# Attention and expert kernel: new step order within a unit, separate stack semaphores for plain and rotated scores, moved side tiles, output stores and expert-branch waits

A Trainium2 kernel in raw Bass, reviewed for correctness before it was run.

## The reference

~~~python
import numpy as np
import jax
import jax.numpy as jnp
def _softmax(x, axis=-1):
    return jax.nn.softmax(x, axis=axis)
def _gelu(x):
    return jax.nn.gelu(x, approximate=True)
def _silu(x):
    return jax.nn.silu(x)
def _sigmoid(x):
    return jax.nn.sigmoid(x)
def _layernorm(x, axis=-1, eps=1e-05):
    m = jnp.mean(x, axis=axis, keepdims=True)
    v = jnp.var(x, axis=axis, keepdims=True)
    return (x - m) / jnp.sqrt(v + eps)
def _scatter_add(tgt, idx, src, axis=0):
    return tgt.at[idx].add(src)
def _segment_sum(src, seg, n):
    return jax.ops.segment_sum(src, seg, n)
kernel_name = 'mk_seq_preln_d1_jaxref_r4_d279df'
def setup_inputs(seed: int=0):
    np.random.seed(seed)
    _w = jnp.asarray
    def _L0_attn_setup():
        import jax, jax.numpy as jnp
        import numpy as np
        N_HEADS = 16
        def _rope_tables(C, d_head):
            i = jnp.arange(d_head // 2, dtype=jnp.float32)
            theta = jnp.power(10000.0, -2.0 * (i - 1.0) / d_head)
            ang = jnp.arange(C, dtype=jnp.float32)[:, None] * theta[None, :]
            return (jnp.cos(ang), jnp.sin(ang))
        def _rotate(t, cos, sin):
            te, to = (t[..., 0::2], t[..., 1::2])
            re = te * cos - to * sin
            ro = te * sin + to * cos
            return jnp.stack([re, ro], axis=-1).reshape(t.shape)
        key = jax.random.key(seed)
        k1, k2, k3 = jax.random.split(key, 3)
        B, C, D = (2, 512, 256)
        x = jax.random.normal(k1, (B, C, D), dtype=jnp.float32)
        Wqkv = jax.random.normal(k2, (D, 3 * D), dtype=jnp.float32) * 0.02
        Wout = jax.random.normal(k3, (D, D), dtype=jnp.float32) * 0.02
        bout = jnp.zeros((D,), dtype=jnp.float32)
        return {'x': x, 'Wqkv': Wqkv, 'Wout': Wout, 'bout': bout}
    _L0_attn_in = _L0_attn_setup()
    def _L0_ffn_setup():
        import jax, jax.numpy as jnp
        import numpy as np
        D_MODEL = 256
        EXPERT_DIM = 128
        N_EXPERTS = 8
        TOP_K = 2
        def _sq_relu(h):
            return jnp.square(jax.nn.relu(h))
        key = jax.random.key(seed)
        ks = jax.random.split(key, 6)
        s = 0.02
        x = jax.random.normal(ks[0], (2, 512, D_MODEL), dtype=jnp.float32)
        Ws1 = jax.random.normal(ks[1], (D_MODEL, EXPERT_DIM), dtype=jnp.float32) * s
        Ws2 = jax.random.normal(ks[2], (EXPERT_DIM, D_MODEL), dtype=jnp.float32) * s
        W1 = jax.random.normal(ks[3], (N_EXPERTS, D_MODEL, EXPERT_DIM), dtype=jnp.float32) * s
        W2 = jax.random.normal(ks[4], (N_EXPERTS, EXPERT_DIM, D_MODEL), dtype=jnp.float32) * s
        Wr = jax.random.normal(ks[5], (D_MODEL, N_EXPERTS), dtype=jnp.float32) * s
        return {'x': x, 'Ws1': Ws1, 'Ws2': Ws2, 'W1': W1, 'W2': W2, 'Wr': Wr}
    _L0_ffn_in = _L0_ffn_setup()
    _d = {'L0_attn_x': _L0_attn_in['x'], 'L0_attn_Wqkv': _L0_attn_in['Wqkv'], 'L0_attn_Wout': _L0_attn_in['Wout'], 'L0_attn_bout': _L0_attn_in['bout'], 'L0_ffn_Ws1': _L0_ffn_in['Ws1'], 'L0_ffn_Ws2': _L0_ffn_in['Ws2'], 'L0_ffn_W1': _L0_ffn_in['W1'], 'L0_ffn_W2': _L0_ffn_in['W2'], 'L0_ffn_Wr': _L0_ffn_in['Wr']}
    _x0 = _d['L0_attn_x']
    _d['L0_attn_x'] = jax.random.normal(jax.random.fold_in(jax.random.key(seed), 1), (8, 1024, 256), dtype=_x0.dtype)
    del _x0
    return _d
def reference(L0_attn_x, L0_attn_Wqkv, L0_attn_Wout, L0_attn_bout, L0_ffn_Ws1, L0_ffn_Ws2, L0_ffn_W1, L0_ffn_W2, L0_ffn_Wr):
    def _L0_attn_ref(x, Wqkv, Wout, bout):
        import jax, jax.numpy as jnp
        import numpy as np
        N_HEADS = 16
        def _rope_tables(C, d_head):
            i = jnp.arange(d_head // 2, dtype=jnp.float32)
            theta = jnp.power(10000.0, -2.0 * (i - 1.0) / d_head)
            ang = jnp.arange(C, dtype=jnp.float32)[:, None] * theta[None, :]
            return (jnp.cos(ang), jnp.sin(ang))
        def _rotate(t, cos, sin):
            te, to = (t[..., 0::2], t[..., 1::2])
            re = te * cos - to * sin
            ro = te * sin + to * cos
            return jnp.stack([re, ro], axis=-1).reshape(t.shape)
        B, C, D = x.shape
        H = N_HEADS
        dh = D // H
        qkv = x @ Wqkv
        q, k, v = jnp.split(qkv, 3, axis=-1)
        q = q.reshape(B, C, H, dh).transpose(0, 2, 1, 3)
        k = k.reshape(B, C, H, dh).transpose(0, 2, 1, 3)
        v = v.reshape(B, C, H, dh).transpose(0, 2, 1, 3)
        cos, sin = _rope_tables(C, dh)
        q_rot = _rotate(q, cos, sin)
        k_rot = _rotate(k, cos, sin)
        scale = 1.0 / jnp.sqrt(jnp.asarray(dh, dtype=x.dtype))
        num = jnp.exp(jnp.einsum('bhqd,bhkd->bhqk', q_rot, k_rot) * scale)
        den = jnp.sum(jnp.exp(jnp.einsum('bhqd,bhkd->bhqk', q, k) * scale), axis=-1, keepdims=True)
        attn = num / den
        causal = jnp.tril(jnp.ones((C, C), dtype=bool))
        attn = jnp.where(causal[None, None], attn, 0.0)
        y = jnp.einsum('bhqk,bhkd->bhqd', attn, v)
        y = y.transpose(0, 2, 1, 3).reshape(B, C, D)
        return y @ Wout + bout
    def _L0_ffn_ref(x, Ws1, Ws2, W1, W2, Wr):
        import jax, jax.numpy as jnp
        import numpy as np
        D_MODEL = 256
        EXPERT_DIM = 128
        N_EXPERTS = 8
        TOP_K = 2
        def _sq_relu(h):
            return jnp.square(jax.nn.relu(h))
        shape = x.shape
        xf = x.reshape(-1, D_MODEL)
        out_shared = _sq_relu(xf @ Ws1) @ Ws2
        logits = xf @ Wr
        top_vals, top_idx = jax.lax.top_k(logits, TOP_K)
        rw = jax.nn.softmax(top_vals.astype(jnp.float32), axis=-1).astype(x.dtype)
        onehot = jax.nn.one_hot(top_idx, N_EXPERTS, dtype=x.dtype)
        prob = jnp.einsum('tk,tke->te', rw, onehot)
        prob = jnp.trunc(prob)
        h = _sq_relu(jnp.einsum('td,edf->tef', xf, W1))
        y = jnp.einsum('tef,efd->ted', h, W2)
        out_routed = jnp.einsum('ted,te->td', y, prob)
        return (out_shared + out_routed).reshape(shape)
    x = L0_attn_x
    x = x + _L0_attn_ref(_layernorm(x, axis=-1), L0_attn_Wqkv, L0_attn_Wout, L0_attn_bout)
    x = x + _L0_ffn_ref(_layernorm(x, axis=-1), L0_ffn_Ws1, L0_ffn_Ws2, L0_ffn_W1, L0_ffn_W2, L0_ffn_Wr)
    return x
_drawn_inputs = setup_inputs
def setup_inputs(seed=0):
    import zlib
    import numpy as np
    out = dict(_drawn_inputs(seed))
    spreads = {'L0_attn_bout': (0.0, 0.1)}
    factors = {}
    for name, (base, spread) in spreads.items():
        noise = np.random.default_rng([zlib.crc32(name.encode()), seed]).standard_normal(out[name].shape)
        drawn = base * np.exp(spread * noise) if base else spread * noise
        out[name] = jnp.asarray(drawn.astype(out[name].dtype))
    for name, factor in factors.items():
        out[name] = (out[name] * factor).astype(out[name].dtype)
    return out
~~~

## The kernel before

This version passed the check below.

Parts that the change does not touch are left out, as marked.

~~~python
import concourse.bass as bass
from concourse import mybir
from contextlib import ExitStack
import numpy as np
F32 = mybir.dt.float32
BF16 = mybir.dt.bfloat16
I32 = mybir.dt.int32
ALU = mybir.AluOpType
ACT = mybir.ActivationFunctionType
AXIS_X = mybir.AxisListType.X
B, C, D = 8, 1024, 256
H, DH = 16, 16
HG = 4
G = H // HG
P = 128
NB = C // P
KC = D // P
E, F = 8, 128
HALF = C // 2
PARTS, TERMS = 3, 6
ROWS = TERMS * DH
EPS = 1e-5
SCALE = 1.0 / DH ** 0.5
RING = 3
Q_TERMS = (0, 0, 0, 1, 1, 2)
K_TERMS = (0, 1, 2, 0, 1, 0)
FILLS = 2 * 2 * TERMS
CHUNKS = [
    [(0, 0, 0, 512, 512), (1, 0, 1, 512, 512)],
    [(0, 0, 2, 512, 512), (1, 0, 3, 512, 512)],
    [(0, 0, 4, 512, 512), (1, 0, 7, 896, 128), (1, 128, 5, 640, 384)],
    [(0, 0, 0, 0, 512), (1, 0, 6, 768, 256), (1, 256, 2, 256, 256)],
    [(0, 0, 1, 128, 384), (0, 384, 3, 384, 128)],
]
DIAGONALS = {2: [(0, 2, 512), (640, 1, 0)], 3: [(0, 2, 512), (768, 1, 0)], 4: [(0, 2, 384)]}
MASKS = {c: len(d) * HG for c, d in DIAGONALS.items()}
MASKS_UNIT = sum(MASKS.values())
def unit_steps():
    steps, dens = [], [("den", j, i) for j in range(HG) for i in range(NB)]
    for c, count in zip(range(5), (7, 7, 6, 6, 6)):
        steps += [("num", c, j) for j in (range(HG) if c < 4 else range(0, HG, 2))]
        steps += [dens.pop(0) for _ in range(count)]
    return steps
STEPS = unit_steps()
NSTEP = len(STEPS)
LAST_STEP = {c: max(s for s, x in enumerate(STEPS) if x[:2] == ("num", c)) for c in range(5)}
FIRST_DEN = next(s for s, x in enumerate(STEPS) if x[0] == "den")
PIECES = [(0, 0), (0, 1), (1, 0), (1, 1), (2, 0), (2, 1), (2, 2), (3, 1), (3, 0), (3, 2), (4, 0), (4, 1)]
PV_STEPS = [
    (6, 11, 21, 22, 30, 32, 34, 39, 42, 43, 47, 49),
    (8, 10, 16, 22, 32, 33, 36, 39, 42, 43, 47, 49),
    (8, 10, 16, 20, 30, 32, 34, 39, 42, 43, 47, 49),
    (7, 10, 17, 20, 30, 32, 37, 39, 42, 43, 47, 49),
]
PV_AT = [dict(zip(steps, PIECES)) for steps in PV_STEPS]
CHUNK_END = [(0, 1), (1, 1), (2, 2), (3, 2), (4, 1)]
Y_FIRST, Y_LAST = [(0, 0), (3, 0)], [(3, 1), (4, 1)]
TAKE_Y = [42, 41, 40, 41]
LOW_LAG = 3
RECIPROCALS = 27
SIDE = [
    {0: ("v", 0), 4: ("v", 1), 9: ("qk", 0), 13: ("v", 2), 16: ("qk", 1), 19: ("qk", 2), 26: ("qk", 3),
     28: ("v", 3)},
    {0: ("qk", 0), 7: ("qk", 1), 11: ("qk", 2), 18: ("qk", 3), 24: ("norm", 0), 26: ("norm", 1),
     28: ("acc", 0), 29: ("acc", 1), 35: ("acc", 2), 38: ("acc", 3)},
    {0: ("qk", 0), 5: ("t2", 0), 7: ("qk", 1), 8: ("t2", 1), 11: ("qk", 2), 15: ("t2", 2), 17: ("qk", 3),
     19: ("t2", 3), 24: ("route", 0), 25: ("route", 1), 28: ("norm", 0), 31: ("norm", 1), 35: ("acc", 0),
     37: ("acc", 1), 39: ("route", 2), 41: ("acc", 2), 44: ("acc", 3)},
    {0: ("xt", 0), 3: ("xt", 1), 5: ("xt", 2), 8: ("xt", 3), 11: ("qk", 0), 16: ("ffn", 0), 18: ("qk", 1),
     21: ("ffn", 1), 23: ("qk", 2), 28: ("ffn", 2), 31: ("qk", 3), 34: ("ffn", 3), 36: ("ffn", 4),
     38: ("ffn", 5), 41: ("ffn", 6), 45: ("ffn", 7)},
]
IN_TWO = {("v", 0), ("v", 1), ("v", 2), ("v", 3), ("qk", 0), ("qk", 2)}
FFN = [("up", 0), ("up", 1), ("down", 0), ("up", 2), ("down", 1), ("up", 3), ("down", 2), ("down", 3)]
PAIR_OF = {1: 1, 2: 0}
LAST_TILES = [("route", 0), ("ffn", 0), ("ffn", 1), ("route", 1), ("ffn", 2), ("ffn", 3), ("route", 2),
              ("ffn", 4), ("ffn", 5), ("ffn", 6), ("ffn", 7)]
TILES = {"v": 4, "xt": 4, "qk": 4 * G, "norm": 4, "acc": 8, "t2": 4, "route": 3, "ffn": 8, "gen": 12 * E}
STATS2 = (1, 44)
STATS1 = {(1, 47): 0, (2, 7): 1, (2, 11): 2, (2, 14): 3, (2, 48): 4}
COPY = (1, 44)
GAP = (2, 36)
BRANCH = (3, 10)
def runs(kind, g, first, last):
    if first and (kind in ("t2", "route", "ffn") or kind in ("norm", "acc") and PAIR_OF[g] == 1):
        return False
    return not (last and (kind == "xt" or kind == "qk" and g == G - 1))
def block(nc, x, w_qkv, w_out, b_out, ws1, ws2, w1, w2, wr, cos_in, sin_in, out):
    x_v = x.rearrange("b (n p) d -> b p n d", p=P)
    out_v = out.rearrange("b (n p) d -> b p n d", p=P)
    scratch = nc.dram_tensor("qk_parts", (2, PARTS, 2, DH * HG, C), BF16, kind="Internal").ap()
    with ExitStack() as ctx:
        def sb(name, shape, dt=F32):
            return ctx.enter_context(nc.sbuf_tensor(name, shape, dt))
        def ps(name, shape):
            return ctx.enter_context(nc.psum_tensor(name, shape, F32))
        def sem(name):
            return ctx.enter_context(nc.semaphore(name))
        stack = sb("stack", [P, 2, 2, 2, HG * C], BF16)
        probs = sb("probs", [P, 2, HG, C])
        x_in = sb("x_in", [P, NB, D])
        xn = sb("xn", [P, 2, 2, D])
# ... lines 103 to 122 left out
        rot = sb("rot", [P, HALF])
        den = sb("den", [P, 2, NB, HG])
        rden = sb("rden", [P, NB, 2, HG])
        spread = [rest[:, :], rot[:, :]]
        stats = sb("stats", [P, NB, 6])
# ... lines 128 to 135 left out
        top = sb("top", [P, NB, 8])
        gap = sb("gap", [P, NB])
        gap_exp = sb("gap_exp", [P, NB])
        weight = sb("weight", [P, NB])
        prob = sb("prob", [P, NB, E])
        routed = sb("routed", [1, 1])
        routed_i = sb("routed_i", [1, 1], I32)
        gate = sb("gate", [P, 2 * P])
        w1_now = sb("w1_now", [P, KC, F])
        w2_now = sb("w2_now", [P, D])
        scores = ps("scores", [P, RING, 2 * HALF])
        y_ps = ps("y_ps", [P, HALF])
        side = ps("side", [P, HALF])[:, :]
        loaded = sem("loaded")
        tables_loaded = sem("tables_loaded")
        more_loaded = sem("more_loaded")
        consts = sem("consts")
        weights_ready = sem("weights_ready")
        x_loaded = sem("x_loaded")
        plain_sent = sem("plain_sent")
        rot_sent = sem("rot_sent")
        stacked = [sem("stacked0"), sem("stacked1")]
        out_sent = sem("out_sent")
        scores_ready = sem("scores_ready")
        exp_done = sem("exp_done")
        masked = sem("masked")
        chunk_used = sem("chunk_used")
        y_ready = sem("y_ready")
        y_taken = sem("y_taken")
        spread_ready = sem("spread_ready")
        den_used = sem("den_used")
        full = {k: sem(f"{k}_full") for k in TILES}
        taken = {k: sem(f"{k}_taken") for k in TILES}
        xn_ready = sem("xn_ready")
        xn2_ready = sem("xn2_ready")
        raw_ready = sem("raw_ready")
        middle_ready = sem("middle_ready")
        low_ready = sem("low_ready")
        x_acc_used = sem("x_acc_used")
        x_copied = sem("x_copied")
        gap_ready = sem("gap_ready")
        gap_exped = sem("gap_exped")
        weight_ready = sem("weight_ready")
# ... lines 179 to 184 left out
        MORE_LOADS = 13
        held = {e: sem(f"held_{e}") for e in ("sp", "pool", "pe", "dve")}
        def at1(b, per, k):
            return b * per + k + 1
# ... lines 189 to 191 left out
            n %= 2 * RING
            return scores[:, n // 2, n % 2 * HALF:(n % 2 + 1) * HALF]
        def at(b, per, k):
            return b * per + k
        stage = probs[:, 0, 0, 0:KC * 2 * D].rearrange("p (k n) -> p k n", k=KC)
        @program.sync
        def _(sp):
            w_qkv_v = w_qkv.rearrange("(k p) n -> p k n", p=P)
            sp.dma_start(x_in[:, :, :], x_v[0]).then_inc(x_loaded, 16)
            sp.dma_start(stage, w_qkv_v[:, :, 0:2 * D]).then_inc(loaded, 16)
            sp.dma_start(cos_sb[:, :], cos_in).then_inc(tables_loaded, 16)
            sp.dma_start(sin_sb[:, :], sin_in).then_inc(tables_loaded, 16)
            sp.dma_start(w_v[:, :, :], w_qkv_v[:, :, 2 * D:3 * D]).then_inc(more_loaded, 16)
            wo_v = w_out.rearrange("(p a j d) n -> a j d p n", p=2, a=2, j=HG)
            for a in range(2):
                for j in range(HG):
                    sp.dma_start(w_o[32 * j + DH * a:32 * j + DH * (a + 1), :, :], wo_v[a, j]).then_inc(more_loaded, 16)
            sp.dma_start(bias[:, :], b_out.rearrange("(a n) -> a n", a=1).to_broadcast([P, D])).then_inc(more_loaded, 16)
            sp.dma_start(ws1_sb[:, :, :], ws1.rearrange("(k p) f -> p k f", p=P)).then_inc(more_loaded, 16)
            sp.dma_start(ws2_sb[:, :], ws2).then_inc(more_loaded, 16)
            sp.dma_start(wr_sb[:, :, 0:E], wr.rearrange("(k p) e -> p k e", p=P)).then_inc(more_loaded, 16)
            def send_parts(b, g, outs=None):
                parity = g % 2
                if not (isinstance(b, int) and b == 0 and g == 0):
                    sp.wait_ge(stacked[1 - parity], at(b, 2 * FILLS * 16, (g + parity) // 2 * FILLS * 16))
                    sp.sem_inc(held["sp"], 1)
                for half in range(2):
                    for kind, sent in ((0, plain_sent), (1, rot_sent)):
                        sp.wait_ge(low_ready, at(b, 16, 4 * g + 2 * half + kind + 1))
                        sp.sem_inc(held["sp"], 1)
                        sp.dma_start(scratch[kind, :, :, :, half * HALF:(half + 1) * HALF].rearrange("c s r t -> (s r) c t"),
                                     parts[:, kind, :, :]).then_inc(sent, 16)
                        if half == 1:
                            if kind == 0 and not (isinstance(b, int) and b == 0 and g < 2):
                                sp.wait_ge(scores_ready, at(b, G * NSTEP, (g - 1) * NSTEP))
                                sp.sem_inc(held["sp"], 1)
                            fill_stacks(b, g, kind, sent)
                    if outs is not None:
                        send_out(outs, half)
            def fill_stacks(b, g, kind, sent):
                parity = g % 2
                sp.wait_ge(sent, at(b, 8 * 16, 2 * 16 * (g + 1)))
                sp.sem_inc(held["sp"], 1)
                src = scratch[kind].rearrange("c s (d h) t -> c s d (h t)", h=HG)
                for a, terms in enumerate((Q_TERMS, K_TERMS)):
                    for term, part in enumerate(terms):
                        sp.dma_start(stack[term:ROWS:TERMS, parity, kind, a, :], src[part, a]).then_inc(stacked[parity], 16)
            def batch(b, first, last):
                for g in range(G):
                    if g < G - 1:
                        send_parts(b, g + 1)
                    elif not last:
                        send_parts(b + 1, 0, None if first else b - 1)
                    if g == 1 and not last:
                        sp.wait_ge(x_copied, at(b, 1, 1))
                        sp.sem_inc(held["sp"], 1)
                        sp.dma_start(x_in[:, :, :], x_v[b + 1]).then_inc(x_loaded, 16)
                if not first:
                    for pair in range(0 if last else 2, G):
                        send_out(b - 1, pair)
            def send_out(b, g):
                sp.wait_ge(out_ready, at(b, G, g + 1))
                sp.sem_inc(held["sp"], 1)
                sp.dma_start(out_v[b][:, 2 * g:2 * g + 2, :], x_mid[:, 2 * g:2 * g + 2, :]).then_inc(out_sent, 16)
            sp.sem_inc(out_sent, 1)
            send_parts(0, 0)
            batch(0, True, False)
            with sp.Fori(1, B - 1) as b:
                batch(b, False, False)
            batch(B - 1, False, True)
            sp.wait_ge(taken["gen"], at1(B - 1, TILES["gen"], TILES["gen"]))
            for g in range(G):
                send_out(B - 1, g)
            sp.wait_ge(out_sent, at1(B, 16 * G, 0))
        @program.gpsimd
        def _(pool):
            nc.gpsimd.memset(ones[:, :], 1.0).then_inc(consts, 1)
            nc.gpsimd.memset(wr_sb[:, :, E:32], 0.0).then_inc(consts, 1)
            nc.gpsimd.memset(ident[:, :], 0.0).then_inc(consts, 1)
            nc.gpsimd.memset(swap[:, :], 0.0).then_inc(consts, 1)
            nc.gpsimd.memset(v_sb[:, :, :, :, :], 0.0).then_inc(consts, 1)
            pool.wait_ge(consts, 5)
            swap_v = swap[:, :].rearrange("p (u w v) -> p w u v", w=2, v=HG)
            for w in range(2):
                nc.gpsimd.affine_select(out=swap_v[:, w], in_=swap_v[:, w], compare_op=ALU.not_equal, fill=1.0,
                                        base=-HG * (1 - w), pattern=[[-2 * HG, P // (2 * HG)], [-1, HG]],
                                        channel_multiplier=1).then_inc(consts, 1)
            nc.gpsimd.affine_select(out=ident[:, :], in_=ident[:, :], compare_op=ALU.not_equal, fill=1.0, base=0,
                                    pattern=[[-1, P]], channel_multiplier=1).then_inc(consts, 1)
            def mask(b, g, c):
                for j in range(HG):
                    step = LAST_STEP[c] - (HG - 1 - j if c < 4 else 1 - j // 2)
                    pool.wait_ge(exp_done, at(b, G * NSTEP, g * NSTEP + step + 1))
                    pool.sem_inc(held["pool"], 1)
                    for col, n, stride in DIAGONALS[c]:
                        p = probs[:, (5 * g + c) % 2, j, :]
# ... lines 288 to 301 left out
            def load_experts(b):
                pool.wait_ge(routed_ready, at(b, 1, 1))
                pool.sem_inc(held["pool"], 1)
                count = pool.value_load(routed_i[0:1, 0:1], min_val=0, max_val=C)
                with pool.If(count > 0):
                    with pool.Fori(0, E) as e:
                        pool.wait_ge(taken["gen"], at1(b, TILES["gen"], 0) + e * 12)
                        pool.sem_inc(held["pool"], 1)
                        pool.dma_start(w1_now[:, :, :], w1[bass.ds(e, 1)].rearrange("e (k p) f -> p (e k) f", p=P)
                                       ).then_inc(expert_loaded, 16)
                        pool.dma_start(w2_now[:, :], w2[bass.ds(e, 1)].rearrange("e f d -> f (e d)")
                                       ).then_inc(expert_loaded, 16)
                with pool.Else():
                    pool.sem_inc(expert_loaded, 32 * E)
            def batch(b, first, last):
                for g in range(G):
                    for s in range(NSTEP):
                        if (g, s) == COPY:
                            if not first:
                                pool.wait_ge(x_acc_used, at(b, 1, 0))
                            else:
# ... lines 323 to 329 left out
                        kind, t = SIDE[g].get(s - LOW_LAG, ("none", 0))
                        if kind == "qk" and runs("qk", g, first, last):
                            b1, g1 = (b, g + 1) if g < G - 1 else (b + 1, 0)
                            low_part(b1, g1, t)
# ... lines 334 to 390 left out
        def _(pe):
# ... lines 392 to 445 left out
            def xt_tile(b, t, side=side):
                pe.wait_ge(xn_ready, at(b, 4, t + 1))
                for k in range(KC):
                    for i in range(2):
                        mm = nc.tensor.transpose(side[:, (2 * k + i) * P:(2 * k + i + 1) * P], xn[:, t % 2, i, k * P:(k + 1) * P],
                                                 ident[:, :])
                mm.then_inc(full["xt"], 1)
            def qk_tile(b, g, t, k, side=side):
                half = t // 2
                if t % 2 == 0:
                    if t == 0 and k == 0 and g == 0:
                        pe.wait_ge(taken["xt"], at(b, 4, 4))
                    mm = nc.tensor.matmul(side, w_qk[:, k, g, :], xnt[:, k, half * HALF:(half + 1) * HALF],
                                          start=k == 0, stop=k == KC - 1)
                    if k == 0:
                        return
                else:
                    pe.wait_ge(low_ready, at(b, 16, 4 * g + t))
                    for i in range(PARTS):
                        mm = nc.tensor.matmul(side, swap[:, :], parts[:, 0, i, :], start=i == 0, stop=i == PARTS - 1)
                mm.then_inc(full["qk"], 1)
            def norm_tile(b, pair, t, side=side):
                pe.wait_ge(spread_ready, at(b, 4, 2 * pair + t + 1))
                for i in range(NB // 2):
                    mm = nc.tensor.transpose(side[:, i * P:(i + 1) * P], spread[t][:, i * P:(i + 1) * P], ident[:, :])
                mm.then_inc(full["norm"], 1)
            def acc_tile(b, pair, t, side=side):
                if t == 0:
                    pe.wait_ge(taken["norm"], at(b, 4, 2 * pair + 2))
                for i in range(2):
                    mm = nc.tensor.matmul(side[:, i * D:(i + 1) * D], y_sb[:, pair, (2 * t + i) * P:(2 * t + i + 1) * P],
                                          w_o[:, pair, :], start=True, stop=True)
                mm.then_inc(full["acc"], 1)
            def t2_tile(b, t, side=side):
                pe.wait_ge(xn2_ready, at(b, 4, t + 1))
                for k in range(KC):
                    for i in range(2):
                        mm = nc.tensor.transpose(side[:, (2 * k + i) * P:(2 * k + i + 1) * P], xn[:, t % 2, i, k * P:(k + 1) * P],
                                                 ident[:, :])
                mm.then_inc(full["t2"], 1)
            def route_tile(b, t, side=side):
                if t == 0:
                    pe.wait_ge(taken["t2"], at(b, 4, 4))
                    for k in range(KC):
                        for j in range(4):
                            mm = nc.tensor.matmul(side[32 * j:32 * j + 32, 0:2 * P], wr_sb[:, k, :],
                                                  xn2t[:, k, 2 * j * P:2 * (j + 1) * P], start=k == 0, stop=k == KC - 1,
                                                  tile_position=(0, 32 * j), skip_group_check=True)
                elif t == 1:
                    pe.wait_ge(taken["route"], at(b, TILES["route"], 1))
                    for i in range(2):
                        mm = nc.tensor.transpose(side[:, i * P:(i + 1) * P], logits_t[:, i * P:(i + 1) * P], ident[:, :])
                else:
                    pe.wait_ge(weight_ready, at(b, 1, 1))
                    mm = nc.tensor.matmul(side[:, 0:NB], ones[:, :], weight[:, :], start=True, stop=True)
                mm.then_inc(full["route"], 1)
            def ffn_tile(b, t, side=side):
                what, pair = FFN[t]
                if what == "up":
                    for k in range(KC):
                        mm = nc.tensor.matmul(side[:, 0:2 * P], ws1_sb[:, k, :], xn2t[:, k, 2 * pair * P:2 * (pair + 1) * P],
                                              start=k == 0, stop=k == KC - 1)
                else:
                    pe.wait_ge(hidden_ready, at(b, 4, pair + 1))
                    for i in range(2):
                        mm = nc.tensor.matmul(side[:, i * D:(i + 1) * D], hidden2[:, pair % 2, i * P:(i + 1) * P], ws2_sb[:, :],
                                              start=True, stop=True)
                mm.then_inc(full["ffn"], 1)
            def experts(b):
                pe.wait_ge(routed_ready, at(b, 1, 1))
                pe.sem_inc(held["pe"], 1)
                count = pe.value_load(routed_i[0:1, 0:1], min_val=0, max_val=C)
                with pe.If(count > 0):
                    with pe.Fori(0, E) as e:
                        base = at1(b, TILES["gen"], 0) + e * 12
                        pe.wait_ge(expert_loaded, at(b, 32 * E, 32) + e * 32)
                        pe.sem_inc(held["pe"], 1)
                        for pair in range(4):
                            pe.wait_ge(gate_ready, at(b, 4 * E, pair + 1) + e * 4)
                            pe.wait_ge(taken["gen"], base + 3 * pair)
                            for i in range(2):
                                mm = nc.tensor.transpose(side[:, i * P:(i + 1) * P], gate[:, i * P:(i + 1) * P], ident[:, :])
                            mm.then_inc(full["gen"], 1)
                            pe.wait_ge(taken["gen"], base + (3 * pair + 1))
                            for k in range(KC):
                                mm = nc.tensor.matmul(side[:, 0:2 * P], w1_now[:, k, :], xn2t[:, k, 2 * pair * P:2 * (pair + 1) * P],
                                                      start=k == 0, stop=k == KC - 1)
                            mm.then_inc(full["gen"], 1)
                            pe.wait_ge(taken["gen"], base + (3 * pair + 2))
                            for i in range(2):
                                mm = nc.tensor.matmul(side[:, i * D:(i + 1) * D], hidden[:, i * P:(i + 1) * P], w2_now[:, :],
                                                      start=True, stop=True)
                            mm.then_inc(full["gen"], 1)
                with pe.Else():
                    pe.sem_inc(full["gen"], TILES["gen"])
            def tile_of(b, g, kind, t):
                if kind == "qk":
                    return (b, 4 * (g + 1) + t) if g < G - 1 else (b + 1, t)
                if kind in ("norm", "acc"):
                    pair = PAIR_OF[g]
                    return b - pair, TILES[kind] // 2 * pair + t
                return (b if kind == "v" else b + 1 if kind == "xt" else b - 1), t
            def side_step(b, first, last, g, s, before):
                second = (s - 1) in SIDE[g] and SIDE[g][s - 1] in IN_TWO
                if not second and s not in SIDE[g]:
                    return before
                kind, t = SIDE[g][s - 1 if second else s]
                if not runs(kind, g, first, last):
                    return before
                bb, n = tile_of(b, g, kind, t)
                if not second:
                    for k0, b0, n0 in before:
                        pe.wait_ge(taken[k0], (at1 if k0 in ("ffn", "gen") else at)(b0, TILES[k0], n0 + 1))
                if kind == "v":
                    v_tile(bb, t, int(second))
                elif kind == "xt":
                    xt_tile(bb, t)
                elif kind == "qk":
                    qk_tile(bb, n // 4, t, int(second))
                elif kind == "norm":
                    norm_tile(bb, n // 2, t)
                elif kind == "acc":
                    acc_tile(bb, n // 4, t)
                elif kind == "t2":
                    t2_tile(bb, t)
                elif kind == "route":
                    route_tile(bb, t)
                else:
                    ffn_tile(bb, t)
                return [(kind, bb, n)]
            def batch(b, first, last):
                before = [("qk", b, 3)] + ([] if first else [("ffn", b - 2, TILES["ffn"] - 1)])
                for g in range(G):
                    parity = g % 2
                    pe.wait_ge(stacked[parity], at(b, 2 * FILLS * 16, (g // 2 + 1) * FILLS * 16))
                    for s, step in enumerate(STEPS):
                        scores_step(b, first, g, s, step)
                        if s in PV_AT[g]:
                            heads_step(b, first, g, s)
                        before = side_step(b, first, last, g, s, before)
                        if (g, s) == BRANCH and not first:
                            for k0, b0, n0 in before:
                                pe.wait_ge(taken[k0], at(b0, TILES[k0], n0 + 1))
                            experts(b - 1)
                            before = before + [("gen", b - 1, TILES["gen"] - 1)]
            for t in range(4):
                xt_tile(0, t, bank(t))
            pe.wait_ge(weights_ready, 1)
            for t in range(4):
                for k in range(KC if t % 2 == 0 else 1):
                    qk_tile(0, 0, t, k, bank(4 + t))
            pe.wait_ge(more_loaded, 16 * MORE_LOADS)
            batch(0, True, False)
            with pe.Fori(1, B - 1) as b:
                batch(b, False, False)
            batch(B - 1, False, True)
            last = B - 1
            for t in range(2):
                norm_tile(last, 1, t, bank(t))
            for t in range(4):
                acc_tile(last, 1, t, bank(2 + t))
            for t in range(4):
                t2_tile(last, t, bank(t))
            pe.wait_ge(taken["t2"], at(last, 4, 4))
            for n, (kind, t) in enumerate(LAST_TILES):
                if n >= 4:
                    k0, t0 = LAST_TILES[n - 4]
                    pe.wait_ge(taken[k0], (at1 if k0 == "ffn" else at)(last, TILES[k0], t0 + 1))
                (route_tile if kind == "route" else ffn_tile)(last, t, bank(n % 4))
            pe.wait_ge(taken["ffn"], at1(last - 1, TILES["ffn"], TILES["ffn"]))
            experts(last)
        @program.vector
        def _(dve):
            def settle():
                dve.drain()
            def inverse_root(n, var, result):
                v, a, y = (r[:, 0:n] for r in root)
                nc.vector.tensor_scalar(v, var, EPS, None, ALU.add)
                settle()
                nc.vector.tensor_scalar(a.bitcast(I32), v.bitcast(I32), 1, None, ALU.logical_shift_right)
                settle()
                nc.vector.tensor_scalar(y.bitcast(I32), a.bitcast(I32), -1.0, float(0x5f3759df), ALU.mult, ALU.add)
# ... lines 628 to 650 left out
            def v_tile(b, first, t):
                if t == 0 and not first:
                    dve.wait_ge(chunk_used, at(b, 5 * G, 0))
                dve.wait_ge(full["v"], at(b, 4, t + 1))
                for a in range(2):
                    src = side.rearrange("p (i q a c) -> p i q a c", i=2, a=2, c=HG * DH)[:, :, :, a, :]
                    for i in range(2):
                        last = nc.vector.tensor_copy(
                            v_sb[:, 2 * t + i, :, a, :].rearrange("p (q a h) d -> p q a h d", a=2, h=HG)[:, :, a],
                            src[:, i].rearrange("p q (h d) -> p q h d", d=DH))
                last.then_inc(taken["v"], 1)
            def xt_tile(b, t, side=side):
                dve.wait_ge(full["xt"], at(b, 4, t + 1))
                nc.vector.tensor_copy(xnt[:, :, 2 * t * P:(2 * t + 2) * P], side.rearrange("p (k n) -> p k n", k=KC)
                                      ).then_inc(taken["xt"], 1)
                if t < 2:
                    layernorm(x_in, 0, t + 2, xn_ready)
# ... lines 668 to 674 left out
            def qk_tile(b, g, t, very_first, side=side):
                half = t // 2
                cols = slice(half * HALF, (half + 1) * HALF)
                dve.wait_ge(full["qk"], at(b, 16, 4 * g + t + 1))
                if not (very_first and half == 0):
                    dve.wait_ge((plain_sent, rot_sent)[t % 2], at(b, 8 * 16, 16 * (2 * g + half)))
                if t % 2 == 0:
                    if not (very_first and t == 0):
                        dve.wait_ge(low_ready, at(b, 16, 4 * g + t))
                    nc.vector.tensor_copy(raw[:, :], side).then_inc(taken["qk"], 1)
                    dve.drain().then_inc(raw_ready, 1)
                    split(0, raw[:, :])
                    middle(0)
                else:
                    dve.wait_ge(low_ready, at(b, 16, 4 * g + t))
                    nc.vector.tensor_tensor(rest[:, :], side, sin_sb[:, cols], ALU.mult).then_inc(taken["qk"], 1)
                    settle()
                    nc.vector.tensor_tensor(rot[:, :], rot[:, :], rest[:, :], ALU.add)
# ... lines 693 to 719 left out
            def norm_tile(b, pair, t, side=side):
                dve.wait_ge(full["norm"], at(b, 4, 2 * pair + t + 1))
                y = y_sb[:, pair, (1 - t) * HALF:(2 - t) * HALF]
                nc.vector.tensor_tensor(y, side, y, ALU.mult).then_inc(taken["norm"], 1)
            def acc_tile(b, pair, t, side=side):
                if pair == 0 and t == 0:
# ... lines 726 to 728 left out
                blocks = slice(2 * t, 2 * t + 2)
                dve.wait_ge(full["acc"], at(b, 8, 4 * pair + t + 1))
                src = side.rearrange("p (i d) -> p i d", i=2)
                into = x_mid if pair else x_acc
                nc.vector.tensor_tensor(into[:, blocks, :], src, x_acc[:, blocks, :], ALU.add).then_inc(taken["acc"], 1)
                if pair:
                    if t == 3:
# ... lines 736 to 739 left out
            def t2_tile(b, t, side=side):
                dve.wait_ge(full["t2"], at(b, 4, t + 1))
                nc.vector.tensor_copy(xn2t[:, :, 2 * t * P:(2 * t + 2) * P], side.rearrange("p (k n) -> p k n", k=KC)
                                      ).then_inc(taken["t2"], 1)
                if t < 2:
                    layernorm(x_mid, 1, t + 2, xn2_ready)
            def route_tile(b, t, side=side):
                dve.wait_ge(full["route"], at(b, TILES["route"], t + 1))
                if t == 0:
                    nc.vector.tensor_copy(logits_t[:, :], side[:, 0:2 * P]).then_inc(taken["route"], 1)
                elif t == 1:
                    nc.vector.tensor_copy(logits[:, :, :].rearrange("p (j i) e -> p i j e", i=2),
                                          side[:, 0:2 * P].rearrange("p (i j e) -> p i j e", i=2, j=4)[:, :, :, 0:E]
                                          ).then_inc(taken["route"], 1)
                else:
                    nc.vector.tensor_reduce(routed[:, :], side[0:1, 0:NB], AXIS_X, ALU.add).then_inc(taken["route"], 1)
                    settle()
                    nc.vector.tensor_copy(routed_i[:, :], routed[:, :]).then_inc(routed_ready, 1)
                if t == 1:
# ... lines 759 to 762 left out
                    nc.vector.tensor_tensor(gap[:, :], top[:, :, 1], top[:, :, 0], ALU.subtract).then_inc(gap_ready, 1)
            def route(b):
                dve.wait_ge(gap_exped, at(b, 1, 1))
                nc.vector.tensor_scalar(weight[:, :], gap_exp[:, :], 1.0, None, ALU.add)
                settle()
                nc.vector.reciprocal(weight[:, :], weight[:, :])
                settle()
                nc.vector.tensor_scalar(weight[:, :], weight[:, :], 1.0, None, ALU.is_ge).then_inc(weight_ready, 1)
            def ffn_tile(b, t, side=side):
                what, pair = FFN[t]
                dve.wait_ge(full["ffn"], at(b, TILES["ffn"], t + 1))
                if what == "up":
                    h = hidden2[:, pair % 2, :]
                    nc.vector.tensor_scalar(h, side[:, 0:2 * P], 0.0, None, ALU.max).then_inc(taken["ffn"], 1)
                    settle()
                    nc.vector.tensor_tensor(h, h, h, ALU.mult).then_inc(hidden_ready, 1)
                else:
                    y = x_mid[:, 2 * pair:2 * pair + 2, :]
                    nc.vector.tensor_tensor(y, side.rearrange("p (i d) -> p i d", i=2), y, ALU.add
                                            ).then_inc(taken["ffn"], 1)
                    dve.drain().then_inc(out_ready, 1)
            def experts(b):
                dve.wait_ge(routed_ready, at(b, 1, 1))
                dve.sem_inc(held["dve"], 1)
# ... lines 787 to 902 left out
_INS = ['L0_attn_x', 'L0_attn_Wqkv', 'L0_attn_Wout', 'L0_attn_bout', 'L0_ffn_Ws1', 'L0_ffn_Ws2', 'L0_ffn_W1',
# ... lines 904 to 912 left out
def kernel(**inputs):
# ... lines 914 to 919 left out
    for name in _INS:
        a = _np.ascontiguousarray(inputs[name])
        arrays[f"in_{name}"] = a
        args.append(nc.dram_tensor(f"in_{name}", a.shape, _mybir.dt.from_np(a.dtype), kind="ExternalInput").ap())
    for name, a in zip(("cos", "sin"), rope_tables()):
        arrays[f"in_{name}"] = a
        args.append(nc.dram_tensor(f"in_{name}", a.shape, _mybir.dt.from_np(a.dtype), kind="ExternalInput").ap())
    args.append(nc.dram_tensor("out_0", (B, C, D), _mybir.dt.float32, kind="ExternalOutput").ap())
# ... lines 928 to 931 left out
~~~

## The change

Each unit now opens with seven denominator steps, which need only the plain Q/K stacks, so TensorE can start before the rotated stacks arrive. The single `stacked` pair becomes `plain_stacked` and `rot_stacked`, waited on at `FIRST_DEN` and `FIRST_NUM`. The PV pieces and side tiles are rescheduled to match, and the first of the four output stores moves behind the next batch's first stack fill, where the other three already were. The waits for the side bank ahead of the expert loop move into the taken branch, so the usual zero-count path skips them.

~~~diff
--- before.py
+++ after.py
@@ -23,9 +23,9 @@
 SCALE = 1.0 / DH ** 0.5
 RING = 3
 Q_TERMS = (0, 0, 0, 1, 1, 2)
 K_TERMS = (0, 1, 2, 0, 1, 0)
-FILLS = 2 * 2 * TERMS
+FILLS = 2 * TERMS
 CHUNKS = [
     [(0, 0, 0, 512, 512), (1, 0, 1, 512, 512)],
     [(0, 0, 2, 512, 512), (1, 0, 3, 512, 512)],
     [(0, 0, 4, 512, 512), (1, 0, 7, 896, 128), (1, 128, 5, 640, 384)],
@@ -36,40 +36,40 @@
 MASKS = {c: len(d) * HG for c, d in DIAGONALS.items()}
 MASKS_UNIT = sum(MASKS.values())
 def unit_steps():
     steps, dens = [], [("den", j, i) for j in range(HG) for i in range(NB)]
-    for c, count in zip(range(5), (7, 7, 6, 6, 6)):
-        steps += [("num", c, j) for j in (range(HG) if c < 4 else range(0, HG, 2))]
+    for chunks, count in zip(((), (0, 1), (2,), (3,), (4,)), (7, 7, 6, 6, 6)):
+        steps += [("num", c, j) for c in chunks for j in (range(HG) if c < 4 else range(0, HG, 2))]
         steps += [dens.pop(0) for _ in range(count)]
     return steps
 STEPS = unit_steps()
 NSTEP = len(STEPS)
 LAST_STEP = {c: max(s for s, x in enumerate(STEPS) if x[:2] == ("num", c)) for c in range(5)}
 FIRST_DEN = next(s for s, x in enumerate(STEPS) if x[0] == "den")
+FIRST_NUM = next(s for s, x in enumerate(STEPS) if x[0] == "num")
 PIECES = [(0, 0), (0, 1), (1, 0), (1, 1), (2, 0), (2, 1), (2, 2), (3, 1), (3, 0), (3, 2), (4, 0), (4, 1)]
 PV_STEPS = [
-    (6, 11, 21, 22, 30, 32, 34, 39, 42, 43, 47, 49),
-    (8, 10, 16, 22, 32, 33, 36, 39, 42, 43, 47, 49),
-    (8, 10, 16, 20, 30, 32, 34, 39, 42, 43, 47, 49),
-    (7, 10, 17, 20, 30, 32, 37, 39, 42, 43, 47, 49),
+    (13, 16, 19, 22, 30, 32, 34, 39, 42, 43, 47, 49),
+    (13, 15, 17, 22, 32, 33, 36, 39, 42, 43, 47, 49),
+    (13, 14, 17, 20, 30, 32, 34, 39, 42, 43, 47, 49),
+    (13, 14, 19, 21, 31, 32, 34, 40, 42, 43, 47, 49),
 ]
 PV_AT = [dict(zip(steps, PIECES)) for steps in PV_STEPS]
 CHUNK_END = [(0, 1), (1, 1), (2, 2), (3, 2), (4, 1)]
 Y_FIRST, Y_LAST = [(0, 0), (3, 0)], [(3, 1), (4, 1)]
 TAKE_Y = [42, 41, 40, 41]
 LOW_LAG = 3
 RECIPROCALS = 27
 SIDE = [
-    {0: ("v", 0), 4: ("v", 1), 9: ("qk", 0), 13: ("v", 2), 16: ("qk", 1), 19: ("qk", 2), 26: ("qk", 3),
-     28: ("v", 3)},
-    {0: ("qk", 0), 7: ("qk", 1), 11: ("qk", 2), 18: ("qk", 3), 24: ("norm", 0), 26: ("norm", 1),
+    {0: ("qk", 0), 3: ("v", 0), 6: ("v", 1), 9: ("qk", 1), 11: ("qk", 2), 14: ("v", 2), 17: ("qk", 3), 20: ("v", 3)},
+    {0: ("qk", 0), 8: ("qk", 1), 11: ("qk", 2), 18: ("qk", 3), 24: ("norm", 0), 26: ("norm", 1),
      28: ("acc", 0), 29: ("acc", 1), 35: ("acc", 2), 38: ("acc", 3)},
-    {0: ("qk", 0), 5: ("t2", 0), 7: ("qk", 1), 8: ("t2", 1), 11: ("qk", 2), 15: ("t2", 2), 17: ("qk", 3),
-     19: ("t2", 3), 24: ("route", 0), 25: ("route", 1), 28: ("norm", 0), 31: ("norm", 1), 35: ("acc", 0),
+    {0: ("qk", 0), 4: ("t2", 0), 7: ("qk", 1), 9: ("t2", 1), 11: ("qk", 2), 15: ("t2", 2), 19: ("qk", 3),
+     21: ("t2", 3), 25: ("route", 0), 26: ("route", 1), 29: ("norm", 0), 31: ("norm", 1), 35: ("acc", 0),
      37: ("acc", 1), 39: ("route", 2), 41: ("acc", 2), 44: ("acc", 3)},
-    {0: ("xt", 0), 3: ("xt", 1), 5: ("xt", 2), 8: ("xt", 3), 11: ("qk", 0), 16: ("ffn", 0), 18: ("qk", 1),
-     21: ("ffn", 1), 23: ("qk", 2), 28: ("ffn", 2), 31: ("qk", 3), 34: ("ffn", 3), 36: ("ffn", 4),
-     38: ("ffn", 5), 41: ("ffn", 6), 45: ("ffn", 7)},
+    {0: ("xt", 0), 2: ("xt", 1), 5: ("xt", 2), 7: ("xt", 3), 9: ("qk", 0), 12: ("ffn", 0), 15: ("qk", 1),
+     17: ("qk", 2), 20: ("ffn", 1), 22: ("ffn", 2), 24: ("qk", 3), 27: ("ffn", 3), 30: ("ffn", 4),
+     33: ("ffn", 5), 36: ("ffn", 6), 39: ("ffn", 7)},
 ]
 IN_TWO = {("v", 0), ("v", 1), ("v", 2), ("v", 3), ("qk", 0), ("qk", 2)}
 FFN = [("up", 0), ("up", 1), ("down", 0), ("up", 2), ("down", 1), ("up", 3), ("down", 2), ("down", 3)]
 PAIR_OF = {1: 1, 2: 0}
@@ -153,9 +153,10 @@
         weights_ready = sem("weights_ready")
         x_loaded = sem("x_loaded")
         plain_sent = sem("plain_sent")
         rot_sent = sem("rot_sent")
-        stacked = [sem("stacked0"), sem("stacked1")]
+        plain_stacked = [sem("plain_stacked0"), sem("plain_stacked1")]
+        rot_stacked = [sem("rot_stacked0"), sem("rot_stacked1")]
         out_sent = sem("out_sent")
         scores_ready = sem("scores_ready")
         exp_done = sem("exp_done")
         masked = sem("masked")
@@ -209,27 +210,25 @@
             sp.dma_start(bias[:, :], b_out.rearrange("(a n) -> a n", a=1).to_broadcast([P, D])).then_inc(more_loaded, 16)
             sp.dma_start(ws1_sb[:, :, :], ws1.rearrange("(k p) f -> p k f", p=P)).then_inc(more_loaded, 16)
             sp.dma_start(ws2_sb[:, :], ws2).then_inc(more_loaded, 16)
             sp.dma_start(wr_sb[:, :, 0:E], wr.rearrange("(k p) e -> p k e", p=P)).then_inc(more_loaded, 16)
-            def send_parts(b, g, outs=None):
+            def send_parts(b, g):
                 parity = g % 2
-                if not (isinstance(b, int) and b == 0 and g == 0):
-                    sp.wait_ge(stacked[1 - parity], at(b, 2 * FILLS * 16, (g + parity) // 2 * FILLS * 16))
-                    sp.sem_inc(held["sp"], 1)
                 for half in range(2):
-                    for kind, sent in ((0, plain_sent), (1, rot_sent)):
+                    for kind, sent, stacked in ((0, plain_sent, plain_stacked), (1, rot_sent, rot_stacked)):
+                        if half == 0 and not (isinstance(b, int) and b == 0 and g == 0):
+                            sp.wait_ge(stacked[1 - parity], at(b, 2 * FILLS * 16, (g + parity) // 2 * FILLS * 16))
+                            sp.sem_inc(held["sp"], 1)
                         sp.wait_ge(low_ready, at(b, 16, 4 * g + 2 * half + kind + 1))
                         sp.sem_inc(held["sp"], 1)
                         sp.dma_start(scratch[kind, :, :, :, half * HALF:(half + 1) * HALF].rearrange("c s r t -> (s r) c t"),
                                      parts[:, kind, :, :]).then_inc(sent, 16)
                         if half == 1:
                             if kind == 0 and not (isinstance(b, int) and b == 0 and g < 2):
                                 sp.wait_ge(scores_ready, at(b, G * NSTEP, (g - 1) * NSTEP))
                                 sp.sem_inc(held["sp"], 1)
-                            fill_stacks(b, g, kind, sent)
-                    if outs is not None:
-                        send_out(outs, half)
-            def fill_stacks(b, g, kind, sent):
+                            fill_stacks(b, g, kind, sent, stacked)
+            def fill_stacks(b, g, kind, sent, stacked):
                 parity = g % 2
                 sp.wait_ge(sent, at(b, 8 * 16, 2 * 16 * (g + 1)))
                 sp.sem_inc(held["sp"], 1)
                 src = scratch[kind].rearrange("c s (d h) t -> c s d (h t)", h=HG)
@@ -240,15 +239,15 @@
                 for g in range(G):
                     if g < G - 1:
                         send_parts(b, g + 1)
                     elif not last:
-                        send_parts(b + 1, 0, None if first else b - 1)
+                        send_parts(b + 1, 0)
                     if g == 1 and not last:
                         sp.wait_ge(x_copied, at(b, 1, 1))
                         sp.sem_inc(held["sp"], 1)
                         sp.dma_start(x_in[:, :, :], x_v[b + 1]).then_inc(x_loaded, 16)
                 if not first:
-                    for pair in range(0 if last else 2, G):
+                    for pair in range(G):
                         send_out(b - 1, pair)
             def send_out(b, g):
                 sp.wait_ge(out_ready, at(b, G, g + 1))
                 sp.sem_inc(held["sp"], 1)
@@ -510,13 +509,15 @@
                     for i in range(2):
                         mm = nc.tensor.matmul(side[:, i * D:(i + 1) * D], hidden2[:, pair % 2, i * P:(i + 1) * P], ws2_sb[:, :],
                                               start=True, stop=True)
                 mm.then_inc(full["ffn"], 1)
-            def experts(b):
+            def experts(b, before=()):
                 pe.wait_ge(routed_ready, at(b, 1, 1))
                 pe.sem_inc(held["pe"], 1)
                 count = pe.value_load(routed_i[0:1, 0:1], min_val=0, max_val=C)
                 with pe.If(count > 0):
+                    for k0, b0, n0 in before:
+                        pe.wait_ge(taken[k0], at(b0, TILES[k0], n0 + 1))
                     with pe.Fori(0, E) as e:
                         base = at1(b, TILES["gen"], 0) + e * 12
                         pe.wait_ge(expert_loaded, at(b, 32 * E, 32) + e * 32)
                         pe.sem_inc(held["pe"], 1)
@@ -576,18 +577,19 @@
             def batch(b, first, last):
                 before = [("qk", b, 3)] + ([] if first else [("ffn", b - 2, TILES["ffn"] - 1)])
                 for g in range(G):
                     parity = g % 2
-                    pe.wait_ge(stacked[parity], at(b, 2 * FILLS * 16, (g // 2 + 1) * FILLS * 16))
                     for s, step in enumerate(STEPS):
+                        if s == FIRST_DEN:
+                            pe.wait_ge(plain_stacked[parity], at(b, 2 * FILLS * 16, (g // 2 + 1) * FILLS * 16))
+                        if s == FIRST_NUM:
+                            pe.wait_ge(rot_stacked[parity], at(b, 2 * FILLS * 16, (g // 2 + 1) * FILLS * 16))
                         scores_step(b, first, g, s, step)
                         if s in PV_AT[g]:
                             heads_step(b, first, g, s)
                         before = side_step(b, first, last, g, s, before)
                         if (g, s) == BRANCH and not first:
-                            for k0, b0, n0 in before:
-                                pe.wait_ge(taken[k0], at(b0, TILES[k0], n0 + 1))
-                            experts(b - 1)
+                            experts(b - 1, before)
                             before = before + [("gen", b - 1, TILES["gen"] - 1)]
             for t in range(4):
                 xt_tile(0, t, bank(t))
             pe.wait_ge(weights_ready, 1)
~~~

## The check

The check is the build for the chip, then a run in the instruction-level simulator with its race detector on. The run must end, and the outputs must be finite and agree with the reference within bounds. The ways it can end:

A. it passes
B. a data race: two accesses to the same memory (SBUF, PSUM or DRAM) that nothing orders, a PSUM bank conflict among them
C. a semaphore race: a wait that different increments can meet, or an increment or clear that is not ordered with a wait and can change what the wait sees
D. deadlock or hang: instructions wait on each other for ever, whether the build finds the cycle, the simulator stops, or the run times out
E. NaN or inf turns up in an output or on the way
F. wrong values: finite, but they differ from the reference by more than the check allows
G. a read of memory that was never written or still holds another tile's data, or an access out of bounds
H. the build refuses the kernel: no space, an operand or instruction that the hardware rules do not allow, or a check of the builder such as low-precision accumulation
I. the chip stops the program with an error

## The review, before the run

**Fill counts: safe.** Each unit and kind issues 2 operands × 6 terms = 12 DMAs, which matches `FILLS = 2 * TERMS`. Each parity has two units per batch, hence `2 * FILLS * 16` = 384. PE's thresholds are 192 and 384 within a batch.

**Scratch reuse: safe.** Before the first half of each kind, SP waits on that kind's `stacked[1 - parity]`, so the previous unit's reads of `scratch[kind]` are complete. The second half follows in SP order.

**Stack reuse: safe.** `sp.wait_ge(scores_ready, at(b, G * NSTEP, (g - 1) * NSTEP))` precedes both fills and covers unit g-2. It also orders the next increments on a parity semaphore after PE's two waits.

**Step order: safe.** Steps 0-6 are den, 7-10 num 0, 11-14 num 1, and the rest is unchanged, so NSTEP stays 50. Every PV tuple has 12 distinct steps, each after its chunk's last step. The two `probs` slots also work out:
- Chunk 2 (step 22) follows the last chunk 0 piece (at most 16).
- Chunk 3 (step 32) follows chunk 1 (at most 22).
- Chunk 4 (step 42) follows chunk 2 (at most 36).
- The next unit's chunks 0 and 1 follow pieces at 43 and 49.

**Side bank: safe.** No key falls on the second step of an `IN_TWO` tile. v0 to v3 (steps 3, 6, 14, 20) precede the pieces that read their blocks. Pool's low parts stay ahead of the PE tiles that wait for them.

**Expert branch: safe on the zero-count path.** `qk 0` now occupies (3,9) and (3,10), ahead of the branch. The old `before` is still carried, with "gen" appended, so `ffn 0` at step 12 waits for both. A softmax weight of 1.0 is not expected from these small logits, so the body should not run.

**Output stores: safe.** Four stores of batch b-1 follow `send_parts(b + 1, 0)`. Their `out_ready` comes from unit 3, with the last ffn at step 39, and needs nothing later from SP. The total stays 64·B + 1.

**Least trusted: the first unit of batch 0.** The prologue puts qk tiles into `bank(4 + t)`. With `n %= 2 * RING`, t = 0..3 land in banks 4, 5, 0 and 1. DVE reads tile 3 from bank 1 in `tensor_tensor(rest[:, :], side, sin_sb[:, cols], ALU.mult)` and then raises `taken["qk"]` to 4.

Step 0 is a den step over 1024 keys. If it takes ring slot 0, it writes banks 0 and 1.

Before the change, PE waited for all 24 fills of unit 0. The rotated fills follow `low_ready` ≥ 4, which follows DVE's work on tile 3. That chain protected bank 1 without naming it.

Now step 0 waits only for `plain_stacked[0]` ≥ 192. SP issues those fills after `low_ready` ≥ 3, since half 1, kind 0 gives 0 + 2 + 0 + 1. DVE's tile 3 itself starts only after `low_ready` ≥ 3, so its read of bank 1 is on neither side of PE's write.

The wait that would order them is `before = [("qk", b, 3)]`, and it sits in `side_step`, which runs after `scores_step` for step 0. `more_loaded` and `weights_ready` say nothing about tile 3. By time DVE almost surely finishes first, but nothing shown makes PE wait. The Trainium skill's "PSUM — Partial Sum Buffer" calls for a semaphore guard per bank and quadrant.

A wait on `taken["qk"]` inside the unshown `scores_step`, or a ring that does not start at slot 0, would close this. The epilogue's `norm_tile(last, 1, t, bank(t))` shows the same habit of leaning on transitive order for banks. Later batches use `side` for these tiles and are guarded.

**Numerics and initialisation:** unchanged.

Chances: A 37%, B 47%, C 4%, D 6%, E 1%, F 2%, G 1%, H 2%, I 0%.

Forecast: B

## The result

The version failed with a data race.

~~~text
PsumBankConflict: PSUM bank conflict (core 0): PE WRITE(scores) and the earlier DVE READ(scores) both use PSUM bank 1, partitions 0-31, and nothing orders them: the earlier instruction is DVE instruction #54 and engine PE is only synchronized with DVE instructions through #53. Two engines may not access one 2048-byte PSUM bank within the same 32-partition quadrant at the same time, reads included and whether or not their bytes overlap (here partitions 0-127 on DVE and 0-127 on PE): the bank is one single-ported RAM per partition and the hardware does not arbitrate. On trn2 the NEFF runs to completion and NRT reports TRAINIUM_NC_ERROR_TYPE_PSUM_COLLISION (NRT_EXEC_COMPLETED_WITH_ERR, code 1004), a colliding read can return corrupted data and a colliding Activation or DVE write is mostly dropped; measured for every pairing of a PE write, an Activation read or write and a DVE read or write in one block, clean across quadrants and across banks. Order the two with a semaphore wait, or put them on different banks. (neuron-cc's scheduler fences such pairs, in a pass concourse does not run; Tile serializes the accesses to each PSUM bank.)
Prior Instruction I-7463 : DVE TensorTensor wait:S[low_ready]>=3 out=[dt.float32@rest_set:[[512, 128], [1, 512]]] in=[dt.float32@scores_set+512:[[3072, 128], [1, 512]], dt.float32@sin_sb_set+512:[[1024, 128], [1, 512]]] op=AluOpType.mult  update:S[qk_taken]++1
Current Instruction I-3086 :  PE Matmult out=[dt.float32@scores_set+512:[[3072, 128], [1, 512]]] in=[dt.bfloat16@stack_set+4608:[[32768, 96], [1, 512]], dt.bfloat16@stack_set:[[32768, 96], [1, 128]]] start_tensor_calc=True stop_tensor_calc=True tile_size=(128, 128) tile_position=(0, 0)  update:S[scores_ready]++1
~~~

## The repair

A later version passed the same check. Against the failing version:

~~~diff
--- before.py
+++ after.py
@@ -511,18 +511,19 @@
                                               start=True, stop=True)
                 mm.then_inc(full["ffn"], 1)
             def experts(b, before=()):
                 pe.wait_ge(routed_ready, at(b, 1, 1))
                 pe.sem_inc(held["pe"], 1)
                 count = pe.value_load(routed_i[0:1, 0:1], min_val=0, max_val=C)
                 with pe.If(count > 0):
                     for k0, b0, n0 in before:
                         pe.wait_ge(taken[k0], at(b0, TILES[k0], n0 + 1))
+                        pe.sem_inc(held["pe"], 1)
                     with pe.Fori(0, E) as e:
                         base = at1(b, TILES["gen"], 0) + e * 12
                         pe.wait_ge(expert_loaded, at(b, 32 * E, 32) + e * 32)
                         pe.sem_inc(held["pe"], 1)
                         for pair in range(4):
                             pe.wait_ge(gate_ready, at(b, 4 * E, pair + 1) + e * 4)
                             pe.wait_ge(taken["gen"], base + 3 * pair)
                             for i in range(2):
                                 mm = nc.tensor.transpose(side[:, i * P:(i + 1) * P], gate[:, i * P:(i + 1) * P], ident[:, :])
@@ -591,18 +592,19 @@
                             experts(b - 1, before)
                             before = before + [("gen", b - 1, TILES["gen"] - 1)]
             for t in range(4):
                 xt_tile(0, t, bank(t))
             pe.wait_ge(weights_ready, 1)
             for t in range(4):
                 for k in range(KC if t % 2 == 0 else 1):
                     qk_tile(0, 0, t, k, bank(4 + t))
             pe.wait_ge(more_loaded, 16 * MORE_LOADS)
+            pe.wait_ge(taken["qk"], 4)
             batch(0, True, False)
             with pe.Fori(1, B - 1) as b:
                 batch(b, False, False)
             batch(B - 1, False, True)
             last = B - 1
             for t in range(2):
                 norm_tile(last, 1, t, bank(t))
             for t in range(4):
                 acc_tile(last, 1, t, bank(2 + t))
~~~

## Which parts matter

Each of these was run through the same check:

- only the part of the repair at lines 520 to 520 (from `with pe.Fori(0, E) as e:`) of the failing version: failed with a data race, as before
- only the part of the repair at lines 600 to 600 (from `batch(0, True, False)`) of the failing version: passed the check

## Why

**The conflict.** The two accesses meet in PSUM bank 1 of `scores`, in the first unit of batch 0.

- The reader is DVE's work on prologue qk tile 3. PE put that tile in `bank(4 + t)`, and with `n %= 2 * RING`, 4 + 3 = 7 becomes bank 1. The tool shows the read at `scores_set+512` (512 fp32 is one bank), with `sin_sb_set+512`, the second half. This is `nc.vector.tensor_tensor(rest[:, :], side, sin_sb[:, cols], ALU.mult)`.
- The writer is PE's den step with j = 0 and i = 0, its second matmul of 512 keys. `stack` holds HG * C = 4096 columns per operand. Element 4608 = 4096 + 512 is therefore the plain K stack of parity 0 from key 512, and element 0 is the plain Q stack. That is `STEPS[0]` after the change.

**Why the order was lost.** Before the change, PE began the unit with `pe.wait_ge(stacked[parity], ...)`. For unit 0 this was 1 × 24 × 16 = 384, which needs all 24 fills.

The last 12 are the rotated fills. SP issues them only after `low_ready` reaches 4, the count for tile 3's rotated parts, which are made from DVE's result. The bank 1 read therefore came before PE's first score, although no line said so.

After the change, `FIRST_DEN` is step 0 and PE waits there only for `plain_stacked[0]` ≥ 192. SP issues those 12 fills after `low_ready` ≥ 3. The DVE multiply itself waits for `low_ready` ≥ 3, as the message shows. Both the read and the write follow that count, and neither follows the other.

The report that PE is synchronized only through DVE instruction #53, while the read is #54, fits this. The wait `before = [("qk", b, 3)]` names the right tile. It runs inside `side_step`, after `scores_step` has already issued step 0.

**The repair.** `pe.wait_ge(taken["qk"], 4)`, just before `batch(0, True, False)`, is the cure. DVE raises `taken["qk"]` once per tile, on the instruction that reads the bank. Four means that all four prologue tiles have been read, so it also covers banks 4, 5 and 0. No fifth increment can satisfy it early, because PE produces tile 4 only inside `batch`.

The wait orders the real accesses and does not merely quiet the checker. It does not wait for the rotated fills either, so the early start on plain scores is kept.

The runs of parts decide the rest. That line alone passed. `pe.sem_inc(held["pe"], 1)` inside the expert branch, alone, failed with a data race as before. It has nothing to do with this fault, and the check passes without it. What it is for when the branch is taken, the evidence does not settle.

## On a chip

Nothing in the program orders the pair, and the Trainium skill's PSUM page says such a collision is not arbitrated: the run ends with status 1004 and the colliding read can return wrong data. In practice harm looks unlikely, an inference from the code: PE's first score must still wait for the second half's plain store to scratch and then the plain stack fills, while DVE needs PE's swap matmuls for tile 3, the first half's rotated store (`rot_sent` ≥ 16), which SP issues before that plain store, and then one multiply of 512 columns.

## The review in hindsight

The review was right in both letter and place. The deciding step was to ask what the old combined wait had guaranteed beyond the stacks. It traced the 24 fills back to `low_ready` ≥ 4 and to DVE's tile 3, then compared that with the new threshold: "SP issues those fills after `low_ready` ≥ 3". With the bank arithmetic for `bank(4 + t)`, that gave the exact pair in the tool's message. It also saw that `before = [("qk", b, 3)]` runs too late for step 0.

It left open whether the den step takes ring slot 0, since the body of `scores_step` is not printed. The message confirms that it does.

One remark was not followed up: the epilogue's `norm_tile(last, 1, t, bank(t))` was said to show "the same habit", without tracing its order. The repaired version leaves those lines alone and passes the check, which does not contradict the remark: an order may hold through other waits.

## What to carry to other kernels

When one wait is split into two so that an engine may start earlier, list everything the old wait implied through its chain of producers, not only the buffer it is named after. Here the combined fill count also protected a PSUM bank lent to prologue tiles. Give each borrowed bank its own wait on the reader's completion count, placed before the first write in code order, since a correct wait one call later does not help. PSUM must be guarded by bank and quadrant, reads included.
